# Attention stage: softmax denominators of the second key/value head for the middle key blocks summed by accumulating DMA instead of by matmul

A Trainium2 kernel in raw Bass, reviewed for correctness before it was run.

## The reference

~~~python
import numpy as np
import jax
import jax.numpy as jnp
def _softmax(x, axis=-1):
    return jax.nn.softmax(x, axis=axis)
def _gelu(x):
    return jax.nn.gelu(x, approximate=True)
def _silu(x):
    return jax.nn.silu(x)
def _sigmoid(x):
    return jax.nn.sigmoid(x)
def _layernorm(x, axis=-1, eps=1e-05):
    m = jnp.mean(x, axis=axis, keepdims=True)
    v = jnp.var(x, axis=axis, keepdims=True)
    return (x - m) / jnp.sqrt(v + eps)
def _scatter_add(tgt, idx, src, axis=0):
    return tgt.at[idx].add(src)
def _segment_sum(src, seg, n):
    return jax.ops.segment_sum(src, seg, n)
kernel_name = 'mk_adj_ffn_d1_adj_r2_994187'
def setup_inputs(seed: int=0):
    np.random.seed(seed)
    _w = jnp.asarray
    def _rec_inputs():
        import jax
        import jax.numpy as jnp
        _gk = jax.random.key(seed)
        x = -0.0005207 + 1.001 * jax.random.normal(jax.random.fold_in(_gk, 1), (8192, 128), jnp.float32)
        _w = (1.0 + jnp.arange(8192, dtype=jnp.float32)) ** (-0.5)
        _w = _w / _w.mean()
        _pij = jnp.clip(0.00195312 * _w[:, None] * _w[None, :], 0.0, 1.0)
        _a = jax.random.uniform(jax.random.fold_in(_gk, 2), (8192, 8192)) < _pij
        _a = jnp.logical_or(_a, jnp.eye(8192, dtype=bool))
        _af = _a.astype(jnp.float32)
        _af = _af * jax.random.uniform(jax.random.fold_in(_gk, 3), (8192, 8192), jnp.float32, 0.05, 1)
        adj = _af
        return (x, adj)
    x, adj = _rec_inputs()
    def _L0_gnn_setup():
        import jax, jax.numpy as jnp
        import numpy as np
        N = 4096
        D_IN = 128
        D_OUT = 128
        key = jax.random.key(seed)
        k1, k2, k3 = jax.random.split(key, 3)
        x = jax.random.normal(k1, (N, D_IN), dtype=jnp.float32)
        adj = jax.random.uniform(k2, (N, N), dtype=jnp.float32)
        W = jax.random.normal(k3, (D_OUT, D_IN), dtype=jnp.float32) * (1.0 / np.sqrt(D_IN))
        return {'x': x, 'adj': adj, 'W': W}
    _L0_gnn_all = _L0_gnn_setup()
    _L0_gnn_in = {k: v for k, v in _L0_gnn_all.items() if k in ('W',)}
    del _L0_gnn_all
    def _L0_ffn_setup():
        import jax, jax.numpy as jnp
        import numpy as np
        B, T, C = (64, 192, 128)
        NH, NKV = (4, 2)
        HD = C // NH
        NREP = NH // NKV
        NE, TOPK = (8, 2)
        HID = int(8 / 3 * C)
        EPS_RMS = 1e-06
        def _rope_tables(t_len):
            inv_freq = 1.0 / 10000.0 ** (np.arange(0, HD, 2, dtype=np.float32) / HD)
            t = np.arange(t_len, dtype=np.float32)
            freqs = np.outer(t, inv_freq)
            emb = np.concatenate([freqs, freqs], axis=-1)
            return (jnp.asarray(np.cos(emb)), jnp.asarray(np.sin(emb)))
        def _rotate_half(x):
            h = x.shape[-1] // 2
            return jnp.concatenate([-x[..., h:], x[..., :h]], axis=-1)
        def _rmsnorm(v, w):
            return v * jax.lax.rsqrt(jnp.mean(v * v, axis=-1, keepdims=True) + EPS_RMS) * w
        key = jax.random.key(seed)
        ks = jax.random.split(key, 10)
        s = lambda k, shape: jax.random.normal(k, shape, jnp.float32) * 0.02
        return {'x': jax.random.normal(ks[0], (B, T, C), jnp.float32), 'ln1_w': jnp.ones((C,), jnp.float32), 'ln2_w': jnp.ones((C,), jnp.float32), 'wq': s(ks[1], (NH * HD, C)), 'wk': s(ks[2], (NKV * HD, C)), 'wv': s(ks[3], (NKV * HD, C)), 'wo': s(ks[4], (C, C)), 'router_w': s(ks[5], (NE, C)), 'w1': s(ks[6], (NE, HID, C)), 'w2': s(ks[7], (NE, C, HID)), 'w3': s(ks[8], (NE, HID, C))}
    _L0_ffn_all = _L0_ffn_setup()
    _L0_ffn_in = {k: v for k, v in _L0_ffn_all.items() if k in ('ln1_w', 'ln2_w', 'wq', 'wk', 'wv', 'wo', 'router_w', 'w1', 'w2', 'w3')}
    del _L0_ffn_all
    return {'x': x, 'adj': adj, 'L0_gnn_W': _L0_gnn_in['W'], 'L0_ffn_ln1_w': _L0_ffn_in['ln1_w'], 'L0_ffn_ln2_w': _L0_ffn_in['ln2_w'], 'L0_ffn_wq': _L0_ffn_in['wq'], 'L0_ffn_wk': _L0_ffn_in['wk'], 'L0_ffn_wv': _L0_ffn_in['wv'], 'L0_ffn_wo': _L0_ffn_in['wo'], 'L0_ffn_router_w': _L0_ffn_in['router_w'], 'L0_ffn_w1': _L0_ffn_in['w1'], 'L0_ffn_w2': _L0_ffn_in['w2'], 'L0_ffn_w3': _L0_ffn_in['w3']}
def reference(x, adj, L0_gnn_W, L0_ffn_ln1_w, L0_ffn_ln2_w, L0_ffn_wq, L0_ffn_wk, L0_ffn_wv, L0_ffn_wo, L0_ffn_router_w, L0_ffn_w1, L0_ffn_w2, L0_ffn_w3):
    import jax
    import jax.numpy as jnp
    def _L0_gnn_ref(x, adj, W):
        import jax, jax.numpy as jnp
        import numpy as np
        N = 4096
        D_IN = 128
        D_OUT = 128
        A_hat = adj + jnp.eye(adj.shape[0], dtype=adj.dtype)
        d_inv_sqrt = jnp.sum(A_hat, axis=1) ** (-0.5)
        A_norm = d_inv_sqrt[:, None] * A_hat * d_inv_sqrt[None, :]
        support = x @ W.T
        out = A_norm @ support
        return jax.nn.relu(out)
    def _L0_ffn_ref(x, ln1_w, ln2_w, wq, wk, wv, wo, router_w, w1, w2, w3):
        import jax, jax.numpy as jnp
        import numpy as np
        B, T, C = (64, 192, 128)
        NH, NKV = (4, 2)
        HD = C // NH
        NREP = NH // NKV
        NE, TOPK = (8, 2)
        HID = int(8 / 3 * C)
        EPS_RMS = 1e-06
        def _rope_tables(t_len):
            inv_freq = 1.0 / 10000.0 ** (np.arange(0, HD, 2, dtype=np.float32) / HD)
            t = np.arange(t_len, dtype=np.float32)
            freqs = np.outer(t, inv_freq)
            emb = np.concatenate([freqs, freqs], axis=-1)
            return (jnp.asarray(np.cos(emb)), jnp.asarray(np.sin(emb)))
        def _rotate_half(x):
            h = x.shape[-1] // 2
            return jnp.concatenate([-x[..., h:], x[..., :h]], axis=-1)
        def _rmsnorm(v, w):
            return v * jax.lax.rsqrt(jnp.mean(v * v, axis=-1, keepdims=True) + EPS_RMS) * w
        Bx, Tx, Cx = x.shape
        h = _rmsnorm(x, ln1_w)
        q = (h @ wq.T).reshape(Bx, Tx, NH, HD).transpose(0, 2, 1, 3)
        k = (h @ wk.T).reshape(Bx, Tx, NKV, HD).transpose(0, 2, 1, 3)
        v = (h @ wv.T).reshape(Bx, Tx, NKV, HD).transpose(0, 2, 1, 3)
        cos, sin = _rope_tables(Tx)
        cos, sin = (cos[None, None], sin[None, None])
        q = q * cos + _rotate_half(q) * sin
        k = k * cos + _rotate_half(k) * sin
        k = jnp.repeat(k, NREP, axis=1)
        v = jnp.repeat(v, NREP, axis=1)
        scores = jnp.einsum('bhtd,bhsd->bhts', q, k) / jnp.sqrt(jnp.float32(HD))
        causal = jnp.tril(jnp.ones((Tx, Tx), dtype=bool))
        scores = jnp.where(causal[None, None], scores, jnp.float32(-1e+30))
        att = jax.nn.softmax(scores, axis=-1)
        y = jnp.einsum('bhts,bhsd->bhtd', att, v).transpose(0, 2, 1, 3).reshape(Bx, Tx, Cx)
        x = x + y @ wo.T
        flat = _rmsnorm(x, ln2_w).reshape(-1, Cx)
        probs = jax.nn.softmax(flat @ router_w.T, axis=-1)
        tp, ti = jax.lax.top_k(probs, TOPK)
        tp = tp / (jnp.sum(tp, axis=-1, keepdims=True) + 1e-09)
        weights = jnp.sum(tp[..., None] * jax.nn.one_hot(ti, NE, dtype=flat.dtype), axis=1)
        out = jnp.zeros_like(flat)
        for e in range(NE):
            hh = jax.nn.silu(flat @ w1[e].T) * (flat @ w3[e].T)
            out = out + weights[:, e:e + 1] * (hh @ w2[e].T)
        return x + out.reshape(Bx, Tx, Cx)
    x = x + _L0_gnn_ref(_layernorm(x, axis=-1), adj, L0_gnn_W)
    x = x + _L0_ffn_ref(_layernorm(x, axis=-1)[None], L0_ffn_ln1_w, L0_ffn_ln2_w, L0_ffn_wq, L0_ffn_wk, L0_ffn_wv, L0_ffn_wo, L0_ffn_router_w, L0_ffn_w1, L0_ffn_w2, L0_ffn_w3)[0]
    return x
_drawn_inputs = setup_inputs
def setup_inputs(seed=0):
    import zlib
    import numpy as np
    out = dict(_drawn_inputs(seed))
    spreads = {'L0_ffn_ln1_w': (1.0, 0.6), 'L0_ffn_ln2_w': (1.0, 0.6)}
    factors = {'L0_ffn_wq': 8.0,
     'L0_ffn_wk': 8.0,
     'L0_ffn_wv': 8.0,
     'L0_ffn_wo': 8.0,
     'L0_ffn_router_w': 8.0,
     'L0_ffn_w1': 8.0,
     'L0_ffn_w2': 8.0,
     'L0_ffn_w3': 8.0}
    for name, (base, spread) in spreads.items():
        noise = np.random.default_rng([zlib.crc32(name.encode()), seed]).standard_normal(out[name].shape)
        drawn = base * np.exp(spread * noise) if base else spread * noise
        out[name] = jnp.asarray(drawn.astype(out[name].dtype))
    for name, factor in factors.items():
        out[name] = (out[name] * factor).astype(out[name].dtype)
    return out
~~~

## The kernel before

This version passed the check below.

Parts that the change does not touch are left out, as marked.

~~~python
from contextlib import ExitStack
from itertools import count
import concourse.bass as bass
from concourse import mybir
from concourse.alu_op_type import AluOpType as ALU
F32 = mybir.dt.float32
F16 = mybir.dt.float16
BF16 = mybir.dt.bfloat16
ACT = mybir.ActivationFunctionType
AX_X = mybir.AxisListType.X
ds = bass.ds
P = 128
C = 128
SUB = 4
BT = SUB * P
NH, NKV, HD = 4, 2, 32
NREP = NH // NKV
NE, TOPK = 8, 2
GROUP = 512
ROW = C + 2
NOWHERE = 50000.0
HID = int(8 / 3 * C)
FT = 3
FW = -(-HID // FT)
FWS = [min(FW, HID - f * FW) for f in range(FT)]
LN_EPS = 1e-5
RMS_EPS = 1e-6
MASKED = -1e30
SHIFT_ROW = 3 * HD
STACK = 3 * HD + 1
# ... lines 31 to 39 left out
CENTER_STEPS, SQUARE_STEPS = 3, 2
def center(nc, steps, src, centered, mean):
    steps.then(nc.vector.tensor_reduce(mean, src, AX_X, ALU.add))
    steps.then(nc.vector.tensor_scalar(mean, mean, 1.0 / C, None, ALU.mult))
    steps.then(nc.vector.tensor_tensor(centered, src, over_channels(mean), ALU.subtract))
def mean_square(nc, steps, src, squares, var, eps):
    steps.then(nc.vector.tensor_tensor(squares, src, src, ALU.mult))
    steps.then(nc.vector.tensor_reduce(var, squares, AX_X, ALU.add))
    return nc.vector.tensor_scalar(var, var, 1.0 / C, eps, ALU.mult, ALU.add)
def graph_stage(nc, NB, dram, keep):
    R = min(8, NB)
    PER_SLOT = NB // R
    HALF = NB // 2
    assert NB % R == 0 and NB >= 4 and HALF % 2 == 0
    at_turn = max(1, NB // 2)
    with ExitStack() as ctx:
        sb = lambda name, shape, dt=F32: ctx.enter_context(nc.sbuf_tensor(name, shape, dt))
        ps = lambda name, shape: ctx.enter_context(nc.psum_tensor(name, shape, F32))
        sem = lambda name: ctx.enter_context(nc.semaphore(name))
# ... lines 59 to 142 left out
        def _(sp):
# ... lines 144 to 164 left out
            for g in range(NB):
# ... lines 166 to 170 left out
                load_group(0, g)
            def load_lower(tile, strip):
                sp.dma_start(tile[:], dram["lower"][ds(strip, 1)].rearrange("o p t -> (o p) t")
                             ).then_inc(lower_loaded, 16)
# ... lines 175 to 194 left out
        def _(pool):
# ... lines 196 to 198 left out
            nc.gpsimd.memset(keep["mask_st"][:], 0.0).then_inc(constants_ready, 1)
            nc.gpsimd.memset(keep["ones_heads"][:], 1.0).then_inc(constants_ready, 1)
            pool.wait_ge(constants_ready, 5)
            nc.gpsimd.affine_select(out=ident[:], in_=ident[:], compare_op=ALU.not_equal, fill=1.0, base=0,
# ... lines 203 to 219 left out
            def stack_keys(strip, n):
                pool.wait_ge(split_ready, n + 1)
                cols = ds(strip * BT, BT)
                for kv in range(NKV):
                    row = kv * NREP * HD
                    for part, src in ((0, k_hi), (1, k_lo), (2, k_hi)):
                        pool.dma_start(keep["k_stack"][part * HD:(part + 1) * HD, kv, cols],
                                      src[row:row + HD, :]).then_inc(keys_stacked, 16)
            stack_keys(0, 0)
            with pool.Fori(1, HALF) as p:
# ... lines 230 to 233 left out
        PASS_ONE = CENTER_STEPS + SQUARE_STEPS + 2
        PASS_TWO = 2 + CENTER_STEPS + SQUARE_STEPS + 2 + SQUARE_STEPS + 1 + 8
        @block.vector
        def _(dve):
            with dve.Fori(0, NB) as strip:
# ... lines 239 to 270 left out
                assert steps.n == PASS_ONE, steps.n
            def finish_strip(strip, n, first=False):
                steps = Steps(dve, dve_step, n * PASS_TWO + NB * PASS_ONE)
                here = ds(strip * SUB, SUB)
# ... lines 275 to 315 left out
        def _(act):
# ... lines 317 to 334 left out
            def finish_strip(strip, n, bank, products):
# ... lines 336 to 339 left out
                for tile, name in ((cos, "cos"), (sin, "sin")):
                    act.dma_start(tile[:], dram[name][:, ds(strip * BT, BT)]).then_inc(rope_loaded, 16)
                for norm in range(2):
                    act.wait_ge(var_ready, n * 2 + (NB + norm + 1))
# ... lines 344 to 365 left out
        def _(pe):
            def turn(tile, signal):
                for s in range(SUB):
                    last = nc.tensor.transpose(ps_turn[:, s * P:(s + 1) * P], tile(s), ident[:])
# ... lines 370 to 392 left out
            with pe.Fori(1, NB) as strip:
                for g in range(NB):
                    with pe.If(strip > g):
                        pe.wait_ge(support_scaled, g + 1)
                        pe.wait_ge(slot_loaded[g % R], (strip * PER_SLOT + (g // R + 1)) * 16)
                        for c in range(SUB):
                            last = nc.tensor.matmul(ps_gather[:], support[:, g * SUB + c, :],
                                                    ring[:, g % R, c * BT:(c + 1) * BT],
                                                    start=(g == 0 and c == 0), stop=(c == SUB - 1),
                                                    skip_group_check=True)
                        last.then_inc(group_gathered, 1)
                    with pe.Else():
# ... lines 405 to 408 left out
                pe.wait_ge(lower_copied, strip)
            def gather_group(bank, g, start=False):
                for c in range(SUB):
                    last = nc.tensor.matmul(bank[:], support[:, g * SUB + c, :], ring[:, slot, c * BT:(c + 1) * BT],
                                            start=(start and c == 0), stop=True, skip_group_check=True)
                last.then_inc(group_multiplied, 1)
            def add_lower(bank, tile):
                nc.tensor.matmul(bank[:], ident[:], tile[:], start=True, stop=True, skip_group_check=True)
            def turn_strip(n):
                pe.wait_ge(strip_copied, n + 1)
                turn(lambda s: gathered[:, s * P:(s + 1) * P], strip_turned)
            def turn_h(n):
                pe.wait_ge(h_ready, n + 1)
                turn(lambda s: normed[:, s, :], h_turned)
            def project(n):
                pe.wait_ge(h_copied, n + 1)
                for out, w in ((ps_q, wq), (ps_q_half, wq_half), (ps_k, wk), (ps_k_half, wk_half)):
                    last = nc.tensor.matmul(out[:], w[:], hT[:], start=True, stop=True)
                last.then_inc(qk_ready, 1)
                for s in range(SUB):
                    last = nc.tensor.matmul(ps_v[:, s, :], hT[:, s * P:(s + 1) * P], wv[:], start=True, stop=True)
                last.then_inc(v_ready, 1)
            def finish_strip(q, first_q, n):
# ... lines 432 to 464 left out
def attention_stage(nc, NB, dram, keep):
    N = NB * BT
    SCALE = float(HD) ** -0.5
    PER_CHUNK = NKV
    EXPS = SUB * PER_CHUNK
    TILES = SUB * NH
    GAPS = 4 * SUB
    TURN_GAP = TILES - 3
    COMBINE_GAP = 3
    QBUF = 3
    KEPT = 4
    FILL_ROWS = 8
    FILLED = P * FILL_ROWS * SUB
    BATCH = 4
    FIRST_PREPARED = 8
    first_unit = lambda T: T * (T + 1) // 2
    units_of = lambda T: [T, *range(T)]
    LAST = NB - 1
    batches = [range(R, min(R + BATCH, LAST)) for R in range(0, LAST, BATCH)] + [range(LAST, NB)]
    at_batch = {R: n for Rs in batches for n, R in enumerate(Rs)}
    prepared_at, routed_at, paces, scattered_at = [], [], [], []
    for Rs in batches[:-1]:
        for R in Rs:
            after = FIRST_PREPARED if not R else prepared_at[-1] + 2 if R > Rs[0] else scattered_at[-1]
            prepared_at.append(max(first_unit(R + 1) + 1, after))
        routed_at.append(prepared_at[-1] + 3)
        paces.append(1 if LAST - 1 in Rs else 2)
        scattered_at.append(routed_at[-1] + 4 * paces[-1])
    def preparing(unit):
        for R in range(LAST):
            if prepared_at[R] <= unit < prepared_at[R] + 3:
                yield R, unit - prepared_at[R]
    def routing(unit, i):
        for b, start in enumerate(routed_at):
            gaps, late = divmod((unit - start) * GAPS + i, paces[b])
            if 0 <= gaps < 4 * GAPS and not late:
                yield b, divmod(gaps, GAPS)
    def scattering(unit, j):
        for b, start in enumerate(scattered_at):
            n = (unit - start) * SUB + j
            if 0 <= n < len(batches[b]) * SUB * TOPK:
                yield b, n
    def max_tiles(T, v, i):
        if v == 0:
            return range(2 * i, 2 * i + 2)
        base = 2 * TILES + (v - 1) * TILES
        if v < T:
            return range(base + i, base + i + 1)
        return range(base + min(TILES, i * 4 // 3), base + min(TILES, (i + 1) * 4 // 3))
    with ExitStack() as ctx:
        sb = lambda name, shape, dt=F32: ctx.enter_context(nc.sbuf_tensor(name, shape, dt))
        ps = lambda name, shape: ctx.enter_context(nc.psum_tensor(name, shape, F32))
        sem = lambda name: ctx.enter_context(nc.semaphore(name))
        q_stack = sb("q_stack", [STACK, QBUF, NH, BT], F16)
        probs = sb("probs", [P, SUB, NKV, NREP, BT])
        chunk_sum = sb("chunk_sum", [P, NREP, BT])
        zeros = sb("zeros", [SHIFT_ROW, P], F16)
        even_and_odd = sb("even_and_odd", [P, P])
        unit_max = sb("unit_max", [P, TILES, NB + 1])
        minus_max = sb("minus_max", [P, TILES])
        max_rows = sb("max_rows", [TILES, P], F16)
        parity_sums = sb("parity_sums", [P, BT])
        denominators = sb("denominators", [P, KEPT, BT])
        k_stack, values, attended = keep["k_stack"], keep["v"], keep["attended"]
        empty_rows = sb("empty_rows", [P, SUB * ROW])
        empty_part = sb("empty_part", [P, SUB * C])
        wo = sb("wo", [C, C])
        router = sb("router", [C, NE])
        ln2 = sb("ln2", [C, 1])
        z_in, x1_in = sb("z_in", [P, BT]), sb("x1_in", [P, BT])
        x2 = sb("x2", [P, BATCH, BT])
        squares2 = sb("squares2", [P, BT])
# ... lines 537 to 552 left out
        batch_rows = sb("batch_rows", [P, BATCH, SUB, TOPK, ROW])
        rows_of = lambda b: keep["rows"] if b == len(batches) - 1 else batch_rows
        batch_of = {R: b for b, Rs in enumerate(batches) for R in Rs}
        slot_index, taken = keep["slot_index"], keep["taken"]
        ps_scores = [ps(f"ps_scores{kv}", [P, NREP, BT]) for kv in range(NKV)]
        ps_max = [ps(f"ps_max{n}", [P, BT]) for n in range(2)]
        ps_out = ps("ps_out", [P, BT])
        ps_sum = ps("ps_sum", [P, BT])
        q_loaded = sem("q_loaded")
        bank_filled = sem("bank_filled")
        bank_free = sem("bank_free")
        negated = sem("negated")
        max_rounded = sem("max_rounded")
        shift_placed = sem("shift_placed")
        scores_ready = sem("scores_ready")
        exp_done = sem("exp_done")
        chunk_used = sem("chunk_used")
        chunk_added = sem("chunk_added")
        numerator_copied = sem("numerator_copied")
        sums_copied = sem("sums_copied")
        combined = sem("combined")
        sums_kept = sem("sums_kept")
        inverted = sem("inverted")
        block_divided = sem("block_divided")
        constants_set = sem("constants_set")
        tables_set = sem("tables_set")
        small_in = sem("small_in")
        slots_emptied = sem("slots_emptied")
        parts_emptied = sem("parts_emptied")
        block_loaded = sem("block_loaded")
        x2_ready = sem("x2_ready")
        residual_ready = sem("residual_ready")
        squared = sem("squared")
        squares_summed = sem("squares_summed")
# ... lines 587 to 597 left out
        SMALL = {"wo": wo, "ln2": ln2, "router": router}
        SLOT_FILLS = NE * N // FILLED
        PART_FILLS = TOPK * N // FILLED
        split = lambda tile: tile.rearrange("p (s c) -> p s c", s=SUB)
        @block.sync
        def _(sp):
            def load_queries(T):
                cols = ds(T * BT, BT)
                for part, name in enumerate(("q_hi", "q_hi", "q_lo")):
                    sp.dma_start(q_stack[part * HD:(part + 1) * HD, T % QBUF],
                                 dram[name][:, cols].rearrange("(h d) t -> d h t", d=HD)).then_inc(q_loaded, 16)
            def place_shift(T):
                sp.wait_ge(max_rounded, T + 1)
# ... lines 611 to 621 left out
            for T in range(1, NB - 1):
                if T + 2 < NB:
                    sp.wait_ge(chunk_used, first_unit(T) * SUB)
                    sp.wait_ge(q_loaded, T * 48 + 96)
                    load_queries(T + 2)
# ... lines 627 to 632 left out
            sp.wait_ge(small_in, 16 * len(SMALL))
        @block.gpsimd
        def _(pool):
            def add_chunk(T, unit, j, diagonal):
                lo = j * P if diagonal else 0
                pool.wait_ge(exp_done, unit * EXPS + (PER_CHUNK * j + 1))
                weights = probs[:, j, 0, :, lo:]
                if diagonal and j == 0:
                    if T:
                        pool.wait_ge(combined, T)
                    nc.gpsimd.tensor_copy(chunk_sum[:], weights).then_inc(chunk_added, 1)
                else:
                    pool.wait_ge(chunk_added, unit * SUB + j)
                    nc.gpsimd.tensor_tensor(chunk_sum[:, :, lo:], chunk_sum[:, :, lo:], weights, ALU.add
                                            ).then_inc(chunk_added, 1)
            def divide(R):
                pool.wait_ge(inverted, SUB * (R + 1))
                pool.wait_ge(numerator_copied, R + 1)
                here = attended[:, R * BT:(R + 1) * BT]
                nc.gpsimd.tensor_tensor(here, here, denominators[:, R % KEPT], ALU.mult).then_inc(block_divided, 1)
            def keep_residual(R):
                pool.wait_ge(x2_ready, R + 1)
                pool.wait_ge(block_loaded, 32 * (R + 1))
                nc.gpsimd.tensor_tensor(attended[:, R * BT:(R + 1) * BT], x2[:, at_batch[R]], x1_in[:], ALU.add
                                        ).then_inc(residual_ready, 1)
            def scatter_rows(b, n):
                at, k = n // TOPK, n % TOPK
                earlier = batches[b][0] * SUB * TOPK + n
                pool.wait_ge(rows_copied, batches[b][at // SUB] + 1)
                pool.wait_ge(slots_ready, b + 1)
                if earlier:
                    pool.wait_ge(rows_scattered, 16 * earlier)
                else:
                    pool.wait_ge(slots_emptied, 16 * (SLOT_FILLS + 1))
                pool.indirect_dma_start(dram["slots"], bass.IndirectOffsetOnAxis(slot_index[:, at, k:k + 1], 0),
# ... lines 668 to 682 left out
            nc.gpsimd.memset(ones_bf[:], 1.0).then_inc(tables_set, 1)
            pool.wait_ge(tables_set, 5)
            nc.gpsimd.affine_select(out=before[:], in_=before[:], compare_op=ALU.is_gt, fill=0.0, base=0,
                                    pattern=[[1, P]], channel_multiplier=-1).then_inc(tables_set, 1)
            def count_up(out, pattern, base=0, per_partition=0):
                nc.gpsimd.iota(out, pattern, base=base, channel_multiplier=per_partition,
                               allow_small_or_imprecise_dtypes=True).then_inc(tables_set, 1)
            count_up(earlier_first[:], [[-1, NE]], base=NE)
            count_up(taken[:], [[N, NE]])
            for k in range(TOPK):
                count_up(target[:, :, :, k], [[BT, NB], [1, SUB]], base=k * N, per_partition=SUB)
            for T in range(NB):
                for n, G in enumerate(units_of(T)):
                    for j in range(SUB):
                        add_chunk(T, first_unit(T) + n, j, n == 0)
                        route(first_unit(T) + n, j)
            divide(LAST)
            keep_residual(LAST)
            pool.wait_ge(rows_scattered, 16 * LAST * SUB * TOPK)
        @block.scalar
        def _(act):
            fills = count()
            def fill_next():
                n = next(fills)
                if n == 0:
                    act.wait_ge(tables_set, 3)
                if n < SLOT_FILLS:
                    act.dma_start(dram["slots"][n * FILLED:(n + 1) * FILLED, :].rearrange(
                        "(p r s) c -> p r (s c)", r=FILL_ROWS, s=SUB),
                        empty_rows[:].unsqueeze(1).to_broadcast([P, FILL_ROWS, SUB * ROW])).then_inc(slots_emptied, 16)
                elif n == SLOT_FILLS:
                    act.dma_start(dram["slots"][NE * N:, :].rearrange("(p s) c -> p (s c)", s=SUB), empty_rows[:]
                                  ).then_inc(slots_emptied, 16)
                elif n <= SLOT_FILLS + 2 * PART_FILLS:
                    chain, at = divmod(n - SLOT_FILLS - 1, PART_FILLS)
                    act.dma_start(dram[f"parts{chain}"][at * FILLED:(at + 1) * FILLED, :].rearrange(
                        "(p r s) c -> p r (s c)", r=FILL_ROWS, s=SUB),
                        empty_part[:].unsqueeze(1).to_broadcast([P, FILL_ROWS, SUB * C])).then_inc(parts_emptied, 16)
            def load_block(R):
                if R:
                    act.wait_ge(x2_ready, R)
                    act.wait_ge(residual_ready, R)
                for tile, name in ((z_in, "z"), (x1_in, "x1")):
                    act.dma_start(tile[:], dram[name][R].rearrange("p s c -> p (s c)")).then_inc(block_loaded, 16)
            def square_block(R):
                act.wait_ge(x2_ready, R + 1)
# ... lines 729 to 739 left out
            def route(unit, j):
# ... lines 741 to 746 left out
                            exponentiate(b)
                for b, n in scattering(unit, j):
                    if n < len(batches[b]):
                        copy_rows(batches[b][n])
                for R in range(NB):
                    if (unit, j) == ((*prepared_at, first_unit(NB) - 3)[R], 2):
                        load_block(R)
            def exponentials(unit, j, diagonal):
                lo = j * P if diagonal else 0
                for kv in range(NKV):
                    act.wait_ge(scores_ready, unit * EXPS + (PER_CHUNK * j + kv + 1))
                    if unit:
                        act.wait_ge(chunk_used, unit * SUB + (j - SUB + 1))
                        if kv == 0:
                            act.wait_ge(chunk_added, unit * SUB + (j - SUB + 1))
                    nc.scalar.activation(probs[:, j, kv, :, lo:], ps_scores[kv][:, :, lo:], ACT.Exp,
                                         scale=SCALE).then_inc(exp_done, 1)
            def copy_sums(T):
                act.wait_ge(chunk_used, first_unit(T + 1) * SUB)
                nc.scalar.copy(attended[:, T * BT:(T + 1) * BT], ps_out[:]).then_inc(numerator_copied, 1)
                if T:
                    act.wait_ge(combined, T)
                nc.scalar.copy(parity_sums[:], ps_sum[:]).then_inc(sums_copied, 1)
            for T in range(NB):
                for n, G in enumerate(units_of(T)):
                    for j in range(SUB):
                        exponentials(first_unit(T) + n, j, n == 0)
                        if j % 2 == 0:
                            fill_next()
                        route(first_unit(T) + n, j)
                copy_sums(T)
            square_block(LAST)
# ... lines 779 to 781 left out
        def _(dve):
            uses = count()
            steps = Steps(dve, route_step, 0)
            then = steps.then
            over_experts = lambda column: column.unsqueeze(2).to_broadcast([P, column.shape[-1], NE])
            def filled_bank():
                n = next(uses)
                dve.wait_ge(bank_filled, n + 1)
                return ps_max[n % 2]
            def reduce_tile(T, n):
                i, unit = n % TILES, n // TILES
                width = (i % SUB + 1) * P if unit == 0 else BT
                at = NB if unit == 0 else T - 1 if unit == 1 else unit - 2
                bank = filled_bank()
                nc.vector.tensor_reduce(unit_max[:, i, at:at + 1], bank[:, 0:width], AX_X, ALU.max).then_inc(bank_free, 1)
            def round_shift(T):
                n = next(uses)
                dve.wait_ge(bank_free, n)
                nc.vector.tensor_reduce(minus_max[:], unit_max[:], AX_X, ALU.max, negate=True).then_inc(negated, 1)
                dve.wait_ge(bank_filled, n + 1)
                if T:
# ... lines 803 to 806 left out
            def keep_denominators(T):
                dve.wait_ge(combined, T + 1)
                if T >= KEPT:
                    dve.wait_ge(block_divided, T - KEPT + 1)
                nc.vector.tensor_copy(denominators[:, T % KEPT], ps_sum[:]).then_inc(sums_kept, 1)
            def invert(R, s):
                here = denominators[:, R % KEPT, s * P:(s + 1) * P]
# ... lines 814 to 928 left out
            def route(unit, i):
# ... lines 930 to 941 left out
                for b, at in routing(unit, i):
# ... lines 943 to 962 left out
                    if at == (3, 1):
                        find_slots(b)
                    if at[0] == 3 and at[1] >= 6 and at[1] % 2 == 0 and (at[1] - 6) // 2 < len(batches[b]):
                        make_rows(batches[b][(at[1] - 6) // 2])
            nc.vector.memset(unit_max[:], -3e38).then_inc(constants_set, 1)
# ... lines 968 to 977 left out
            for T in range(NB):
                for v in range(T + 1):
                    for i in range(GAPS):
                        if T + 1 < NB:
                            for n in max_tiles(T, v, i):
                                reduce_tile(T + 1, n)
                            if T and v == T and i == TURN_GAP:
                                round_shift(T + 1)
                        if T and v == 0 and i == COMBINE_GAP:
                            keep_denominators(T - 1)
                        route(first_unit(T) + v, i)
                if T == 0:
                    round_shift(1)
# ... lines 991 to 1009 left out
            make_rows(LAST)
        @block.tensor
        def _(pe):
            uses = count()
# ... lines 1014 to 1018 left out
            def max_pass(T, n):
                i, unit = n % TILES, n // TILES
                G = (T, T - 1, *range(T - 1))[unit]
                h, s = i // SUB, i % SUB
                diagonal = unit == 0
                width = (s + 1) * P if diagonal else BT
                out = next_bank()
                last = nc.tensor.matmul(out[:, 0:width], q_stack[0:SHIFT_ROW, T % QBUF, h, s * P:(s + 1) * P],
                                        k_stack[0:SHIFT_ROW, h // NREP, G * BT:G * BT + width],
                                        start=True, stop=not diagonal)
                if diagonal:
                    last = nc.tensor.matmul(out[:, width - P:width], keep["ident16"][:], keep["mask_ts"][:],
                                            start=False, stop=True)
                last.then_inc(bank_filled, 1)
            def turn_max(T):
                out = next_bank()
                pe.wait_ge(negated, T + 1)
                nc.tensor.transpose(out[0:TILES, 0:P], minus_max[:], keep["ident"][:]).then_inc(bank_filled, 1)
            def scores(T, unit, G, j, kv, diagonal):
                lo = j * P if diagonal else 0
                if unit or j:
                    pe.wait_ge(exp_done, unit * EXPS + (PER_CHUNK * j + kv - 1))
                keys = k_stack[0:STACK, kv, G * BT + j * P:G * BT + (j + 1) * P]
                for r in range(NREP):
                    last = nc.tensor.matmul(ps_scores[kv][:, r, lo:], keys, q_stack[:, T % QBUF, kv * NREP + r, lo:],
                                            start=True, stop=not diagonal)
                    if diagonal:
                        last = nc.tensor.matmul(ps_scores[kv][:, r, lo:lo + P], keep["ident16"][:],
                                                keep["mask_st"][:], start=False, stop=True)
                last.then_inc(scores_ready, 1)
            def weigh(G, j, diagonal):
                lo = j * P if diagonal else 0
                for h in range(NH):
                    kv = h // NREP
                    last = nc.tensor.matmul(ps_out[h * HD:(h + 1) * HD, lo:], values[:, G * SUB + j, kv * HD:(kv + 1) * HD],
                                            probs[:, j, kv, h % NREP, lo:],
                                            start=(diagonal and j == 0), stop=True, skip_group_check=True)
                return last
            def add_weights(j, diagonal):
                for half, chunk in enumerate((j - 1, j)):
                    lo = chunk * P if diagonal else 0
                    for r in range(NREP):
                        at = half * NREP + r
                        last = nc.tensor.matmul(ps_sum[at * HD:(at + 1) * HD, lo:], keep["ones_heads"][:],
                                                probs[:, chunk, 1, r, lo:],
                                                start=False, stop=True, skip_group_check=True)
                return last
            def clear_sums(T):
                if T:
                    pe.wait_ge(sums_kept, T)
                nc.tensor.matmul(ps_sum[:], zeros[:], k_stack[0:SHIFT_ROW, 0, 0:BT], start=True, stop=True,
                                 skip_group_check=True)
            def combine(T, between=lambda: None):
                pe.wait_ge(sums_copied, T + 1)
                nc.tensor.matmul(ps_sum[:], even_and_odd[:], parity_sums[:], start=True, stop=True,
                                 skip_group_check=True)
                between()
                pe.wait_ge(chunk_added, first_unit(T + 1) * SUB)
                for r in range(NREP):
                    last = nc.tensor.matmul(ps_sum[r * HD:(r + 1) * HD, :], keep["ones_heads"][:], chunk_sum[:, r, :],
                                            start=False, stop=True, skip_group_check=True)
                last.then_inc(combined, 1)
            def project(R):
                out = next_bank()
                pe.wait_ge(block_divided, R + 1)
                for s in range(SUB):
                    at = R * BT + s * P
                    last = nc.tensor.matmul(out[:, s * C:(s + 1) * C], attended[:, at:at + P], wo[:],
                                            start=True, stop=True)
                last.then_inc(bank_filled, 1)
            def turn_block(R):
                out = next_bank()
                pe.wait_ge(x2_ready, R + 1)
                for s in range(SUB):
                    last = nc.tensor.transpose(out[:, s * P:(s + 1) * P], x2[:, at_batch[R], s * P:(s + 1) * P],
                                               keep["ident"][:])
                last.then_inc(bank_filled, 1)
            def find_logits(R):
                out = next_bank()
                pe.wait_ge(x2T_ready, R + 1)
                for s in range(SUB):
                    last = nc.tensor.matmul(out[:, s * NE:(s + 1) * NE], x2T[:, s * P:(s + 1) * P], router[:],
                                            start=True, stop=True)
                last.then_inc(bank_filled, 1)
            def find_places(b):
# ... lines 1104 to 1107 left out
                for h, table in enumerate((before, ones_bf)):
                    last = nc.tensor.matmul(out[:, h * n * NE:(h + 1) * n * NE], table[:], flat, start=True, stop=True)
                last.then_inc(bank_filled, 1)
            def route(unit, i):
# ... lines 1112 to 1122 left out
            def gap(T, v, i):
                if T + 1 < NB:
                    for n in max_tiles(T, v, i):
                        max_pass(T + 1, n)
                    if T and v == T and i == TURN_GAP:
                        turn_max(T + 1)
                route(first_unit(T) + v, i)
            def unit_of_block(T, v):
                unit, G, diagonal = first_unit(T) + v, units_of(T)[v], v == 0
                if diagonal:
                    pe.wait_ge(max_rounded, T + 1)
                    gap(T, v, 0)
                    gap(T, v, 1)
                    pe.wait_ge(shift_placed, T * 16 + 16)
                    for kv in range(NKV):
                        scores(T, unit, G, 0, kv, True)
                for j in range(SUB):
                    paired = not diagonal and j % 2
                    for kv in range(NKV):
                        if j + 1 < SUB:
                            scores(T, unit, G, j + 1, kv, diagonal)
                        elif v < T:
                            scores(T, unit + 1, units_of(T)[v + 1], 0, kv, False)
                        if not (diagonal and j == 0) and not (paired and kv == 0):
                            gap(T, v, 4 * j + kv - bool(paired))
                    pe.wait_ge(exp_done, unit * EXPS + PER_CHUNK * (j + 1))
                    if diagonal and j == 0 and T:
                        pe.wait_ge(numerator_copied, T)
                    weigh(G, j, diagonal)
                    if paired:
                        gap(T, v, 4 * j + 1)
                    gap(T, v, 4 * j + 2)
                    if diagonal and j == 2:
                        clear_sums(T)
                    if j in ((2, 3) if diagonal else (1, 3)):
                        add_weights(j if j % 2 else j - 1, diagonal).then_inc(chunk_used, 2)
                    if diagonal and j == 0 and T:
                        combine(T - 1, lambda: gap(T, v, 3))
                    else:
                        gap(T, v, 4 * j + 3)
            pe.wait_ge(q_loaded, 48)
            for n in range(TILES):
                max_pass(0, n)
            turn_max(0)
            pe.wait_ge(constants_set, 4)
            pe.wait_ge(tables_set, 10)
            pe.wait_ge(small_in, 16 * len(SMALL))
            for T in range(NB):
                if T + 1 < NB:
                    pe.wait_ge(q_loaded, 48 * (T + 2))
# ... lines 1173 to 1181 left out
def expert_stage(nc, NB, dram, keep):
    N = NB * BT
    GROUPS = (TOPK * N + NE * (GROUP - 1)) // GROUP
    STEPS = GROUPS * FT
    LAG = 3
    HB = LAG + 1
    XB = 6
    CHAINS = 2
    LAST = NB - 1
    TOKEN_SCALE, WEIGHT_SCALE, HIDDEN_SCALE = 2.0 ** 4, 2.0 ** 6, 2.0 ** 4
    with ExitStack() as ctx:
        sb = lambda name, shape, dt=F32: ctx.enter_context(nc.sbuf_tensor(f"moe_{name}", shape, dt))
        ps = lambda name, shape: ctx.enter_context(nc.psum_tensor(f"moe_{name}", shape, F32))
        sem = lambda name: ctx.enter_context(nc.semaphore(f"moe_{name}"))
# ... lines 1196 to 1254 left out
        WEIGHTS = ("w1", "w3", "w2")
        split = lambda tile: tile.rearrange("p (s c) -> p s c", s=SUB)
        @block.sync
        def _(sp):
# ... lines 1259 to 1284 left out
        def _(pool):
# ... lines 1286 to 1289 left out
            def count_up(out, pattern):
                nc.gpsimd.iota(out, pattern, base=0, channel_multiplier=0,
                               allow_small_or_imprecise_dtypes=True).then_inc(constants_set, 1)
            count_up(multiples[:], [[GROUP, NB]])
            count_up(numbers[:], [[1, GROUPS]])
# ... lines 1295 to 1444 left out
        def _(pe):
            def turn(out, tile, signal):
                for s in range(SUB):
                    last = nc.tensor.transpose(out[:, s * P:(s + 1) * P], tile(s), ident[:])
                last.then_inc(signal, 1)
            def split_product(out, hi, lo, right_hi, right_lo, start=True, stop=True):
                nc.tensor.matmul(out, hi, right_hi, start=start, stop=False)
                nc.tensor.matmul(out, hi, right_lo, start=False, stop=False)
                return nc.tensor.matmul(out, lo, right_hi, start=False, stop=stop)
            def of_expert(tile, expert, rows, *rest):
                return tile[(rows, ds(expert, 1), *rest)]
            def up(k, expert):
# ... lines 1457 to 1502 left out
def program(nc, N, dram):
    NB = N // BT
    for name, shape, dt in (("x1", (NB, P, SUB, C), F32), ("z", (NB, P, SUB, C), F32),
# ... lines 1506 to 1508 left out
        dram[name] = nc.dram_tensor(f"scratch_{name}", shape, dt, kind="Internal").ap()
    with ExitStack() as ctx:
        own = lambda stack, shapes: {name: stack.enter_context(nc.sbuf_tensor(f"keep_{name}", shape, dt))
# ... lines 1512 to 1521 left out
def rotary_tables(N):
# ... lines 1523 to 1528 left out
    return (np.ascontiguousarray(np.tile(cos.T, (NH, 1)).astype(np.float32)),
            np.ascontiguousarray(np.tile(sin.T, (NH, 1)).astype(np.float32)))
def laid_out(inputs):
    import numpy as np
    a = {k.removeprefix("L0_"): np.asarray(v) for k, v in inputs.items()}
    N = a["x"].shape[0]
    NB = N // BT
# ... lines 1536 to 1552 left out
def kernel(**inputs):
# ... lines 1554 to 1557 left out
    N = arrays["x"].shape[0]
    nc = bacc.Bacc("TRN2", target_bir_lowering=False, num_devices=1)
    dram = {k: nc.dram_tensor(f"in_{k}", v.shape, mybir.dt.from_np(v.dtype), kind="ExternalInput").ap()
            for k, v in arrays.items()}
    dram["out"] = nc.dram_tensor("out", (N, C), F32, kind="ExternalOutput").ap()
# ... lines 1563 to 1566 left out
~~~

## The change

For every query block T, the middle units (neither the diagonal one nor the last) no longer send the weights of key/value head 1 through ones-matmuls into `ps_sum`. The Pool queue adds them into a new SBUF buffer, `unit_sums`, with two DMAs per unit: the first unit of a block copies and later ones accumulate. In the block's last unit the TensorEngine adds `unit_sums` into `ps_sum` once, which takes most of the denominator matmuls off the busiest engine. `chunk_used` is now raised by the value matmul in those units, and ScalarE waits on `pair_added` before it overwrites the weights.

~~~diff
--- before.py
+++ after.py
@@ -489,8 +489,13 @@
             prepared_at.append(max(first_unit(R + 1) + 1, after))
         routed_at.append(prepared_at[-1] + 3)
         paces.append(1 if LAST - 1 in Rs else 2)
         scattered_at.append(routed_at[-1] + 4 * paces[-1])
+    first_added = {}
+    for T in range(NB):
+        for v in range(1, T):
+            first_added[first_unit(T) + v] = v == 1
+    added_before = lambda unit: sum(1 for other in first_added if other < unit)
     def preparing(unit):
         for R in range(LAST):
             if prepared_at[R] <= unit < prepared_at[R] + 3:
                 yield R, unit - prepared_at[R]
@@ -517,8 +522,9 @@
         sem = lambda name: ctx.enter_context(nc.semaphore(name))
         q_stack = sb("q_stack", [STACK, QBUF, NH, BT], F16)
         probs = sb("probs", [P, SUB, NKV, NREP, BT])
         chunk_sum = sb("chunk_sum", [P, NREP, BT])
+        unit_sums = sb("unit_sums", [P, SUB, NREP, BT])
         zeros = sb("zeros", [SHIFT_ROW, P], F16)
         even_and_odd = sb("even_and_odd", [P, P])
         unit_max = sb("unit_max", [P, TILES, NB + 1])
         minus_max = sb("minus_max", [P, TILES])
@@ -567,8 +573,10 @@
         scores_ready = sem("scores_ready")
         exp_done = sem("exp_done")
         chunk_used = sem("chunk_used")
         chunk_added = sem("chunk_added")
+        pair_added = [sem(f"pair_added{n}") for n in range(2)]
+        unit_sums_used = sem("unit_sums_used")
         numerator_copied = sem("numerator_copied")
         sums_copied = sem("sums_copied")
         combined = sem("combined")
         sums_kept = sem("sums_kept")
@@ -644,8 +652,20 @@
                 else:
                     pool.wait_ge(chunk_added, unit * SUB + j)
                     nc.gpsimd.tensor_tensor(chunk_sum[:, :, lo:], chunk_sum[:, :, lo:], weights, ALU.add
                                             ).then_inc(chunk_added, 1)
+            def add_pair(T, unit, pair):
+                pool.wait_ge(exp_done, unit * EXPS + PER_CHUNK * (2 * pair + 2))
+                if added_before(unit):
+                    pool.wait_ge(pair_added[pair], 16 * added_before(unit))
+                out, src = unit_sums[:, 2 * pair:2 * pair + 2], probs[:, 2 * pair:2 * pair + 2, 1]
+                out, src = (tile.rearrange("p c r t -> p c (r t)") for tile in (out, src))
+                if first_added[unit]:
+                    if T > 2:
+                        pool.wait_ge(unit_sums_used, T - 2)
+                    pool.dma_start(out, src).then_inc(pair_added[pair], 16)
+                else:
+                    pool.dma_start(out, src, accum_op=ALU.add).then_inc(pair_added[pair], 16)
             def divide(R):
                 pool.wait_ge(inverted, SUB * (R + 1))
                 pool.wait_ge(numerator_copied, R + 1)
                 here = attended[:, R * BT:(R + 1) * BT]
@@ -694,8 +714,10 @@
             for T in range(NB):
                 for n, G in enumerate(units_of(T)):
                     for j in range(SUB):
                         add_chunk(T, first_unit(T) + n, j, n == 0)
+                        if first_unit(T) + n in first_added and j % 2:
+                            add_pair(T, first_unit(T) + n, j // 2)
                         route(first_unit(T) + n, j)
             divide(LAST)
             keep_residual(LAST)
             pool.wait_ge(rows_scattered, 16 * LAST * SUB * TOPK)
@@ -758,8 +780,10 @@
                     if unit:
                         act.wait_ge(chunk_used, unit * SUB + (j - SUB + 1))
                         if kv == 0:
                             act.wait_ge(chunk_added, unit * SUB + (j - SUB + 1))
+                        elif unit - 1 in first_added:
+                            act.wait_ge(pair_added[j // 2], 16 * added_before(unit))
                     nc.scalar.activation(probs[:, j, kv, :, lo:], ps_scores[kv][:, :, lo:], ACT.Exp,
                                          scale=SCALE).then_inc(exp_done, 1)
             def copy_sums(T):
                 act.wait_ge(chunk_used, first_unit(T + 1) * SUB)
@@ -1062,8 +1086,18 @@
                         last = nc.tensor.matmul(ps_sum[at * HD:(at + 1) * HD, lo:], keep["ones_heads"][:],
                                                 probs[:, chunk, 1, r, lo:],
                                                 start=False, stop=True, skip_group_check=True)
                 return last
+            def add_unit_sums(T):
+                for pair in range(2):
+                    pe.wait_ge(pair_added[pair], 16 * added_before(first_unit(T) + T))
+                    for half in range(2):
+                        for r in range(NREP):
+                            at = half * NREP + r
+                            last = nc.tensor.matmul(ps_sum[at * HD:(at + 1) * HD, :], keep["ones_heads"][:],
+                                                    unit_sums[:, 2 * pair + half, r, :],
+                                                    start=False, stop=True, skip_group_check=True)
+                last.then_inc(unit_sums_used, 1)
             def clear_sums(T):
                 if T:
                     pe.wait_ge(sums_kept, T)
                 nc.tensor.matmul(ps_sum[:], zeros[:], k_stack[0:SHIFT_ROW, 0, 0:BT], start=True, stop=True,
@@ -1136,9 +1170,10 @@
                     pe.wait_ge(shift_placed, T * 16 + 16)
                     for kv in range(NKV):
                         scores(T, unit, G, 0, kv, True)
                 for j in range(SUB):
-                    paired = not diagonal and j % 2
+                    by_dma = unit in first_added
+                    paired = not diagonal and j % 2 and not by_dma
                     for kv in range(NKV):
                         if j + 1 < SUB:
                             scores(T, unit, G, j + 1, kv, diagonal)
                         elif v < T:
@@ -1147,15 +1182,19 @@
                             gap(T, v, 4 * j + kv - bool(paired))
                     pe.wait_ge(exp_done, unit * EXPS + PER_CHUNK * (j + 1))
                     if diagonal and j == 0 and T:
                         pe.wait_ge(numerator_copied, T)
-                    weigh(G, j, diagonal)
+                    last = weigh(G, j, diagonal)
+                    if by_dma:
+                        last.then_inc(chunk_used, 1)
                     if paired:
                         gap(T, v, 4 * j + 1)
                     gap(T, v, 4 * j + 2)
                     if diagonal and j == 2:
                         clear_sums(T)
-                    if j in ((2, 3) if diagonal else (1, 3)):
+                    if v == T and T > 1 and j == 3:
+                        add_unit_sums(T)
+                    if j in ((2, 3) if diagonal else (1, 3)) and not by_dma:
                         add_weights(j if j % 2 else j - 1, diagonal).then_inc(chunk_used, 2)
                     if diagonal and j == 0 and T:
                         combine(T - 1, lambda: gap(T, v, 3))
                     else:
~~~

## The check

The check is the build for the chip, then a run in the instruction-level simulator with its race detector on. The run must end, and the outputs must be finite and agree with the reference within bounds. The ways it can end:

A. it passes
B. a data race: two accesses to the same memory (SBUF, PSUM or DRAM) that nothing orders, a PSUM bank conflict among them
C. a semaphore race: a wait that different increments can meet, or an increment or clear that is not ordered with a wait and can change what the wait sees
D. deadlock or hang: instructions wait on each other for ever, whether the build finds the cycle, the simulator stops, or the run times out
E. NaN or inf turns up in an output or on the way
F. wrong values: finite, but they differ from the reference by more than the check allows
G. a read of memory that was never written or still holds another tile's data, or an access out of bounds
H. the build refuses the kernel: no space, an operand or instruction that the hardware rules do not allow, or a check of the builder such as low-precision accumulation
I. the chip stops the program with an error

## The review, before the run

Numbers used: NB = 16, SUB = 4, EXPS = 8. `first_added` holds units v = 1..T-1 of each T, which is 105 units.

**`probs[:, j, 1]`, written by ScalarE, read by TensorE and now by DMA.** The DMA waits for `unit * EXPS + PER_CHUNK * (2 * pair + 2)`. That is 4 for pair 0 and 8 for pair 1, so both chunks and both heads are written. The next unit's write waits for `chunk_used` (value matmul done). For kv = 1 it also waits for `pair_added[j // 2]` at `16 * added_before(unit)`, and that count includes unit-1. Head 0 stays under `chunk_added`. Safe.

**`chunk_used` counts.** DMA units raise it by 1 at each of four `weigh` calls. Other units raise it by 2 twice. It is still 4 per unit, so `unit * SUB + (j - SUB + 1)`, the query reload and `copy_sums` keep their meaning. All increments come from TensorE in order.

**`unit_sums`, written by DMA, read by TensorE.**
- Successive DMAs on a pair are ordered by `pool.wait_ge(pair_added[pair], 16 * added_before(unit))`, so an accumulate never overlaps an earlier write of the same bytes. The two pairs cover disjoint chunks and have their own semaphores.
- The first DMA of block T waits for `unit_sums_used` at T-2. `add_unit_sums` runs from T = 2 on, so after block T-1 the count is T-2. At T = 3 it is 1. Correct.
- TensorE waits for all units before first_unit(T)+T. For T = 2 that is unit 5, with only unit 4 before it, so the value is 16. Correct.
- v = 1 is a plain copy of full 512-column chunks (middle units are never diagonal), so nothing unwritten is read.

**`ps_sum`.** `clear_sums` starts the bank at the diagonal j = 2, and every `add_weights` and `add_unit_sums` matmul after it uses `start=False`. `add_unit_sums` uses the same rows as `add_weights` (`at = half * NREP + r`, half being chunk parity). It runs before the last `add_weights(...).then_inc(chunk_used, 2)`, so `copy_sums` sees it. `combine` is unchanged.

**Gap order.** With `paired` false, a middle unit calls gaps 4j, 4j+1, 4j+2, 4j+3 once each in order. The `next_bank` sequence still matches VectorE's `uses`.

**Deadlock.** ScalarE at (unit, 0, kv 1) now needs Pool's `add_pair(unit-1, 0)`, which follows Pool's route(unit-1, 0). Before the change, that point blocked ScalarE at chunk 1 of the same unit, so the tie moves one chunk earlier. TensorE can still finish every gap of unit-1, because `scores(unit, 0, kv)` needs only exponentials of unit-1. Pool's exp wait for pair 1 needs `scores(unit, 3, 1)`, issued before gap 9. Only a Pool route step depending on events a whole unit later would close a cycle. Pool's `route` body is hidden, but the schedule puts producers earlier. When TensorE reaches `add_unit_sums`, ScalarE has already passed the same `pair_added` values.

**DMA form.** Both sides are [128, 2, 1024] fp32, and `(r t)` is contiguous on each. The Trainium skill's DMA page ties accumulate to the GpSimd queue, which is where these are issued, and it treats SBUF as a possible accumulate destination. Dim 0 is the partition dim on both sides.

**Numerics.** At most 14 non-negative fp32 terms are added per element, then fp32 ones-matmuls as before.

**Space: the least trusted place.** `unit_sums` costs 16 KiB per partition. The visible attention tensors come to about 113.6 kB with it. The kept tensors (`k_stack` and `attended` at about 32 KiB each, `v` at about 16, rows, masks) come to about 88 kB by inference. Together that is roughly 202 kB, against about 208 KiB (213 kB) usable per the Trainium skill's SBUF page. The hidden tensors (`x2T`, routing tables) look like 6 to 9 kB. It should fit, but with only a few kB to spare. The hidden declarations prevent an exact sum.

Chances: A 79%, B 3%, C 1%, D 4%, E 1%, F 3%, G 1%, H 7%, I 1%.

Forecast: A

## The result

The version passed the check. It also gave the right result on a Trainium2 chip.

## Which parts matter

Each of these was run through the same check:

- the change without its part at lines 648 to 698 (from `def divide(R):`) of the kernel before: deadlocked ("DeadlockException: Deadlock detected! / simulate(): machine quiescent with 53 timeline(s) still parked — deadlock: /   core 0 I-15580: parked on DeviceAcquire { device: Engine { engine: PE, component: WAIT_STAGE }, role: OTHER, parts: DeviceParts { mask: 65535, mode: 0 } }")

## Why

The change adds one buffer, `unit_sums`, two semaphores `pair_added` and one `unit_sums_used`. It also changes which TensorEngine matmuls raise `chunk_used`. Numbers below use N = 8192, so NB = 16 and 105 middle units.

**Accumulating onto the same bytes.** All DMAs of one pair write the same half of `unit_sums`. Each waits first, by `pool.wait_ge(pair_added[pair], 16 * added_before(unit))`, for every earlier one to have landed. The Trainium skill's DMA page (DMA: Bandwidth & Descriptors) says that an accumulate reads its destination and writes it later, with nothing held in between. Without that order, additions could be lost. By the code, ScalarE's wait on the same semaphore, which comes before the exponentials that this DMA waits for, implies the order as well, so dropping the Pool wait alone would still leave the accumulates ordered (not run). The two pairs touch disjoint chunks and have separate semaphores, so a count of 16 cannot be filled by the other pair's transfer.

**Using the buffer again for the next block.** The first DMA of block T is a plain copy, so block T-1 must have been read. `add_unit_sums` first runs at T = 2, so after block T-1 the count is T-2. That is exactly `pool.wait_ge(unit_sums_used, T - 2)`. T = 2 has no earlier reader and is skipped by `if T > 2`. The order also follows from the wait on `exp_done` in `add_pair`: those exponentials need scores that the TensorEngine issues after `add_unit_sums(T - 1)`, and its matmuls complete in program order. So a wait for one less would by the code still be safe (not run).

**Overwriting `probs` for head 1.** In a middle unit, head 1 has two readers, the value matmul and the DMA. The next unit's exponential waits for `chunk_used` and for `act.wait_ge(pair_added[j // 2], 16 * added_before(unit))`, which covers unit-1.

The run without lines 648 to 698 bears on this link. It is read here as removing both `add_pair` and its call. Nothing then raises `pair_added`. By count:
- The first middle unit is 4 (T = 2, v = 1).
- In ScalarE's program, the exponential (unit 5, j = 0, kv = 0) comes first. The wait for `pair_added[0]` ≥ 16 comes next, ahead of kv = 1, so `exp_done` stays at 41.
- In TensorE's program, `scores(5, 1, 0)` needs 41 and `scores(5, 1, 1)` follows, needing 42.
- So TensorE waits for ScalarE, which waits for a DMA that was never issued.

The tool reported a deadlock with an instruction parked on PE. It does not say which wait, so the match with `scores(5, 1, 1)` comes from the code.

**`chunk_used`.** Middle units raise it by one at each of four `weigh` calls. The others raise it by two twice. Both give four per unit, so existing waits such as `first_unit(T + 1) * SUB` keep their meaning. Dropping `and not by_dma` from the condition before `add_weights` would count eight in a middle unit and add head 1's weights a second time (not run).

**`ps_sum`.** `add_unit_sums` stands before the `add_weights(...)` that carries the block's last `chunk_used`. Hence `copy_sums` reads a bank that already holds the middle units. Placed after that increment, it could race with the copy (not run).

**What is not settled.** Pool's `route` and many allocations are left out of the listing. The passing run shows that they fit and do not close a cycle, but not by what margin. No run removes one wait at a time, and no timing is shown.

## On a chip

A simulator pass alone is no proof that the accumulating DMAs keep every addition under the chip's own DMA timing. The Trainium skill's DMA page says that an overlapping write of the same bytes is lost there without any ordering to protect it. Here the code makes each DMA wait for the full count of the one before on the same pair, and the version is stated to have given the right result on a Trainium2 chip. Nothing shown says how many chip runs that covers.

## The review in hindsight

The review was right. Its main step was to follow `unit_sums` through both directions: successive accumulates ordered by `pair_added` ("an accumulate never overlaps an earlier write of the same bytes"), and reuse ordered by `unit_sums_used` at T-2, worked out at T = 3. It did not note that the `exp_done` wait in `add_pair` implies both orders as well. It also recomputed `chunk_used` as four per unit, which closed one way for old waits to go wrong.

Its deadlock paragraph traced ScalarE's new dependence on `add_pair(unit-1, 0)`. The run without the Pool part agrees that these increments are needed for the program to go on.

Two points were left as estimates. "the schedule puts producers earlier" stood in for Pool's `route`, and the space sum of roughly 202 kB used inferred sizes. Both depend on lines left out above, and the review said so and kept weight on H and D. The passing build and run settle that the kernel fits and ends.

## What to carry to other kernels

When work moves from an engine to an accumulating DMA, check at least these orders: the DMA after its source is written, accumulate after accumulate on the same bytes, the reader of the sums after the last accumulate, the first overwrite after the last reader, and the source's next writer after the DMA's completion. The Trainium skill's DMA page says that only the full semaphore count shows the data has landed, so where waits count the single transfers of a chain, as here, give each independent chain its own semaphore, with one transfer in flight on it at a time. When a reader leaves an engine, recount every semaphore which that engine used to raise, per unit and in total. Waits and the increments that feed them must be added together: here, waits without their DMAs deadlocked.
